# Mixture-of-experts token gathers: staging group cut from eight tiles to four, with the group's indirect gathers of tokens and those of first expert outputs issued one at a time

A Trainium2 kernel in raw Bass, reviewed for correctness before it was run.

## The reference

~~~python
import numpy as np
import jax
import jax.numpy as jnp
def _softmax(x, axis=-1):
    return jax.nn.softmax(x, axis=axis)
def _gelu(x):
    return jax.nn.gelu(x, approximate=True)
def _silu(x):
    return jax.nn.silu(x)
def _sigmoid(x):
    return jax.nn.sigmoid(x)
def _layernorm(x, axis=-1, eps=1e-05):
    m = jnp.mean(x, axis=axis, keepdims=True)
    v = jnp.var(x, axis=axis, keepdims=True)
    return (x - m) / jnp.sqrt(v + eps)
def _scatter_add(tgt, idx, src, axis=0):
    return tgt.at[idx].add(src)
def _segment_sum(src, seg, n):
    return jax.ops.segment_sum(src, seg, n)
kernel_name = 'mk_gnn_ffn_d1_gnn_r16_ef57d3'
def setup_inputs(seed: int=0):
    np.random.seed(seed)
    _w = jnp.asarray
    def _rec_inputs():
        import jax
        import jax.numpy as jnp
        _gk = jax.random.key(seed)
        x = -0.0003713 + 1 * jax.random.normal(jax.random.fold_in(_gk, 1), (3125, 256), jnp.float32)
        _s = jax.random.randint(jax.random.fold_in(_gk, 2), (25000,), 0, 3125, jnp.int32)
        _d = jax.random.randint(jax.random.fold_in(_gk, 3), (25000,), 0, 3125, jnp.int32)
        _loop = jnp.arange(3125, dtype=jnp.int32)
        src = jnp.concatenate([_s, _d, _loop])
        dst = jnp.concatenate([_d, _s, _loop])
        _o = jnp.argsort(dst, stable=True)
        src = src[_o]
        dst = dst[_o]
        edge_type_8 = jax.random.randint(jax.random.fold_in(_gk, 12), (53125,), 0, 8, jnp.int32)
        return (x, src, dst, edge_type_8)
    x, src, dst, edge_type_8 = _rec_inputs()
    def _L0_gnn_setup():
        import jax, jax.numpy as jnp
        import numpy as np
        NUM_NODES = 3125
        NUM_EDGES = 50000
        IN_DIM = 256
        OUT_DIM = 256
        NUM_RELATIONS = 8
        key = jax.random.key(seed)
        k1, k2, k3, k4 = jax.random.split(key, 4)
        node_repr = jax.random.normal(k1, (NUM_NODES, IN_DIM), dtype=jnp.float32)
        edge_index = jax.random.randint(k2, (2, NUM_EDGES), 0, NUM_NODES, dtype=jnp.int64)
        edge_types = jax.random.randint(k3, (NUM_EDGES,), 0, NUM_RELATIONS, dtype=jnp.int64)
        limit = float(np.sqrt(6.0 / (IN_DIM + OUT_DIM)))
        weight = jax.random.uniform(k4, (NUM_RELATIONS, OUT_DIM, IN_DIM), dtype=jnp.float32, minval=-limit, maxval=limit)
        bias = jnp.zeros((OUT_DIM,), dtype=jnp.float32)
        return {'node_repr': node_repr, 'weight': weight, 'bias': bias, 'edge_index': edge_index, 'edge_types': edge_types}
    _L0_gnn_all = _L0_gnn_setup()
    _L0_gnn_in = {k: v for k, v in _L0_gnn_all.items() if k in ('weight', 'bias')}
    del _L0_gnn_all
    def _L0_ffn_setup():
        import jax, jax.numpy as jnp
        import numpy as np
        D_MODEL = 256
        N_EXPERTS = 16
        HIDDEN = 512
        SCALE = 0.02
        key = jax.random.key(seed)
        ks = jax.random.split(key, 5)
        x = jax.random.normal(ks[0], (4, 512, D_MODEL), dtype=jnp.float32)
        gate_w = jax.random.normal(ks[1], (D_MODEL, N_EXPERTS), dtype=jnp.float32) * SCALE
        gate_b = jnp.zeros((N_EXPERTS,), dtype=jnp.float32)
        w1 = jax.random.normal(ks[2], (N_EXPERTS, D_MODEL, HIDDEN), dtype=jnp.float32) * SCALE
        w2 = jax.random.normal(ks[3], (N_EXPERTS, D_MODEL, HIDDEN), dtype=jnp.float32) * SCALE
        w3 = jax.random.normal(ks[4], (N_EXPERTS, HIDDEN, D_MODEL), dtype=jnp.float32) * SCALE
        return {'x': x, 'gate_w': gate_w, 'gate_b': gate_b, 'w1': w1, 'w2': w2, 'w3': w3}
    _L0_ffn_all = _L0_ffn_setup()
    _L0_ffn_in = {k: v for k, v in _L0_ffn_all.items() if k in ('gate_w', 'gate_b', 'w1', 'w2', 'w3')}
    del _L0_ffn_all
    return {'x': x, 'src': src, 'dst': dst, 'edge_type_8': edge_type_8, 'L0_gnn_weight': _L0_gnn_in['weight'], 'L0_gnn_bias': _L0_gnn_in['bias'], 'L0_ffn_gate_w': _L0_ffn_in['gate_w'], 'L0_ffn_gate_b': _L0_ffn_in['gate_b'], 'L0_ffn_w1': _L0_ffn_in['w1'], 'L0_ffn_w2': _L0_ffn_in['w2'], 'L0_ffn_w3': _L0_ffn_in['w3']}
def reference(x, src, dst, edge_type_8, L0_gnn_weight, L0_gnn_bias, L0_ffn_gate_w, L0_ffn_gate_b, L0_ffn_w1, L0_ffn_w2, L0_ffn_w3):
    import jax
    import jax.numpy as jnp
    def _L0_gnn_ref(node_repr, weight, bias, edge_index, edge_types):
        import jax, jax.numpy as jnp
        import numpy as np
        NUM_NODES = 3125
        NUM_EDGES = 50000
        IN_DIM = 256
        OUT_DIM = 256
        NUM_RELATIONS = 8
        h_all = jnp.einsum('ni,roi->rno', node_repr, weight)
        src, dst = (edge_index[0], edge_index[1])
        msgs = h_all[edge_types, src]
        messages = jax.ops.segment_sum(msgs, dst, num_segments=node_repr.shape[0])
        return messages + bias
    def _L0_ffn_ref(x, gate_w, gate_b, w1, w2, w3):
        import jax, jax.numpy as jnp
        import numpy as np
        D_MODEL = 256
        N_EXPERTS = 16
        HIDDEN = 512
        SCALE = 0.02
        n_experts = w1.shape[0]
        logits = jnp.einsum('bsd,de->bse', x, gate_w) + gate_b
        probs = jax.nn.softmax(logits, axis=-1)
        top_probs, top_idx = jax.lax.top_k(probs, 2)
        top_probs = top_probs / jnp.sum(top_probs, axis=-1, keepdims=True)
        dispatch = jnp.sum(jax.nn.one_hot(top_idx, n_experts, dtype=x.dtype) * top_probs[..., None], axis=-2)
        h1 = jnp.einsum('bsd,edh->bseh', x, w1)
        h2 = jnp.einsum('bsd,edh->bseh', x, w2)
        hidden = jax.nn.silu(h1) * h2
        expert_out = jnp.einsum('bseh,eho->bseo', hidden, w3)
        return jnp.einsum('bseo,bse->bso', expert_out, dispatch)
    edge_index = jnp.stack([src, dst])
    x = x + _L0_gnn_ref(_layernorm(x, axis=-1), L0_gnn_weight, L0_gnn_bias, edge_index, edge_type_8)
    x = x + _L0_ffn_ref(_layernorm(x, axis=-1)[None], L0_ffn_gate_w, L0_ffn_gate_b, L0_ffn_w1, L0_ffn_w2, L0_ffn_w3)[0]
    return x
_drawn_inputs = setup_inputs
def setup_inputs(seed=0):
    import zlib
    import numpy as np
    out = dict(_drawn_inputs(seed))
    spreads = {'L0_gnn_bias': (0.0, 0.34), 'L0_ffn_gate_b': (0.0, 0.8)}
    factors = {'L0_ffn_gate_w': 8.0, 'L0_ffn_w1': 8.0, 'L0_ffn_w2': 8.0, 'L0_ffn_w3': 8.0}
    for name, (base, spread) in spreads.items():
        noise = np.random.default_rng([zlib.crc32(name.encode()), seed]).standard_normal(out[name].shape)
        drawn = base * np.exp(spread * noise) if base else spread * noise
        out[name] = jnp.asarray(drawn.astype(out[name].dtype))
    for name, factor in factors.items():
        out[name] = (out[name] * factor).astype(out[name].dtype)
    return out
~~~

## The kernel before

This version passed the check below.

Parts that the change does not touch are left out, as marked.

~~~python
from contextlib import ExitStack
import concourse.bass as bass
from concourse import mybir
F32 = mybir.dt.float32
F32R = mybir.dt.float32r
F16 = mybir.dt.float16
I32 = mybir.dt.int32
ALU = mybir.AluOpType
ACT = mybir.ActivationFunctionType
AX = mybir.AxisListType
P = 128
NODES, DIM, RELS = 3125, 256, 8
EDGES = 53125
EXPERTS, HIDDEN = 16, 512
EPS = 1e-5
KT = DIM // P
HT = HIDDEN // P
TP = 125
TILES = NODES // TP
XN = 6
OWN_ROWS = (11, 13, 16, 18, 20, 22, 24)
LOAD = 5
X_LOADS = TILES // LOAD
SPREAD = ((0, 112), (112, TP))
CE = 125
CHUNKS = EDGES // CE
TC = CHUNKS // TILES
GROUPS = ((0, 3), (3, 6), (6, 9), (9, 12), (12, 15), (15, 17))
NG = len(GROUPS)
HALF = NG // 2
GC = 3
EQ, EJ = 85, CHUNKS // 85
HOT = NG
HOT_AHEAD = 3
WIN = 32
KEYS = WIN * RELS
SPAN = 280
MAX_OFF = SPAN - WIN
TK = TP * RELS
BK = SPAN * RELS
GEN_W = 5
GEN_N = TP // GEN_W
SCALE = 2.0 ** 11
LOWEST = -3.0e38
NEVER = -30000.0
RO = RELS * DIM
QW = 512
PAIRS = 2 * NODES
SLOT_TILES = (PAIRS + EXPERTS * P) // P
SLOTS = SLOT_TILES * P
DIRECT = 4
OCT = 8
HALF_OCT = OCT // 2
OCTS = -(-(SLOT_TILES + 2 - DIRECT) // OCT)
XS_TILES = OCTS * OCT
ZT = 7
W12 = 2 * KT * HIDDEN
W3 = HT * DIM
YR = 2 * (W12 + W3) // DIM
LAST_PAIRS = 2
FIRST_PART = 21
HOT_TILES = 18
MID_TOKEN = TILES // 2 * TP
E_STEP = 32
assert TP * TILES == NODES and CE * CHUNKS == EDGES and TC * TILES == CHUNKS and EQ * EJ == CHUNKS
assert GROUPS[-1][1] == TC and HALF == GC and SLOT_TILES % 2 == 0
assert 5 * TILES * EXPERTS + 3 * EXPERTS * EXPERTS <= 2 * KT * BK - 2 * (W12 + W3) and 2 * RO <= KT * BK and SPAN - TP >= P
def build(nc, x, src, dst, etype, w_rel, b_rel, gate_w, gate_b, w1, w2, w3, out):
    x_tab = nc.dram_tensor("x_tab", (NODES, 2 * DIM), F16, kind="Internal").ap()
    x2_tab = nc.dram_tensor("x2_tab", (NODES, DIM), F32, kind="Internal").ap()
    xs_tab = nc.dram_tensor("xs_tab", (XS_TILES * P, DIM), F32, kind="Internal").ap()
    y_tab = nc.dram_tensor("y_tab", (SLOTS, DIM), F32, kind="Internal").ap()
    with ExitStack() as ctx:
        def sb(name, shape, dt=F32):
            return ctx.enter_context(nc.sbuf_tensor(name, shape, dt))
        def sem(name):
            return ctx.enter_context(nc.semaphore(name))
# ... lines 78 to 84 left out
        limit = sb("limit", [P, 1])
        tile_i = sb("tile_i", [1, TILES, NG], I32)
        zero = sb("zero", [P, 1])
        eps = sb("eps", [P, 2])
        x_sb = sb("x_sb", [P, TILES, DIM])
        acc = sb("acc", [TP, TILES, DIM])
        bias = sb("bias", [P, DIM])
# ... lines 92 to 120 left out
        TG = [1, TILES, NG]
# ... lines 122 to 141 left out
        TE = [TP, TILES, EXPERTS]
        ET = [TP, EXPERTS, TILES]
# ... lines 144 to 157 left out
        EE = [TP, EXPERTS, EXPERTS]
# ... lines 159 to 162 left out
        counts = sb("counts", [TP, EXPERTS])
        n_i = sb("n_i", [TP, EXPERTS], I32)
        not_own = sb("not_own", [TP, EXPERTS])
        e_code = sb("e_code", [TP, EXPERTS])
        code_at = sb("code_at", [TP, 1])
        code_diag = sb("code_diag", [TP, SLOT_TILES], F16)
        code_row = sb("code_row", [TP, SLOT_TILES], F16)
        code = sb("code", [TP, 2, TILES], F16)
        value = sb("value", [TP, TILES])
# ... lines 172 to 176 left out
        order_f = sb("order_f", [1, EXPERTS])
        order = sb("order", [1, EXPERTS], I32)
        t_rank = sb("t_rank", [1, EXPERTS])
        upto = sb("upto", [1, 2, TILES])
        upto_i = sb("upto_i", [1, 2, TILES], I32)
        need = sb("need", [1, 2, TILES], I32)
        t_incl = sb("t_incl", [TP, EXPERTS])
        t_off = sb("t_off", [TP, EXPERTS])
        pos_f = sb("pos_f", [TP, 2, TILES])
        pos = sb("pos", [TP, 2, TILES], I32)
        token_i = sb("token_i", [P, 2 * TILES + 1], I32)
        lane = sb("lane", [TP, 1])
        high_i = sb("high_i", [TP, 2, TILES], I32)
        low_f = sb("low_f", [TP, 2, TILES])
        operands = sb("operands", [P, 2 * DIM + 2 * HIDDEN], F32R)
        xsT = operands[:, 0:2 * DIM].rearrange("p (h k n) -> p h k n", h=2, k=KT)
        hidT = operands[:, 2 * DIM:2 * DIM + 2 * HIDDEN].rearrange("p (h k n) -> p h k n", h=2, k=HT)
        hot_room = hot[0:TP, :, :, :].rearrange("p g c k -> p (g c k)")
        got_room = got[0:TP, :, :].rearrange("p c d -> p (c d)")
        got_hots = 2 * (TILES - HOT_TILES) * P
        slot_hot = got_room[:, got_hots:got_hots + 2 * TILES * SLOT_TILES].rearrange("p (n h) -> p n h", h=SLOT_TILES)
        token = sb("token", [P, XS_TILES + DIRECT], I32)
        first_idx = sb("first_idx", [P, DIRECT], I32)
        xs_ahead = sb("xs_ahead", [P, DIRECT - 2, DIM])
        oct_idx = sb("oct_idx", [P, OCT], I32)
        oct_f = sb("oct_f", [1, EXPERTS])
        oct_r = sb("oct_r", [1, EXPERTS], I32)
        oct_end = sb("oct_end", [1, EXPERTS], I32)
        xg = x_sb[:, 0:OCT, :]
        low_hi = sb("low_hi", [TP, 2, TILES])
        is_low = sb("is_low", [TP, 2, TILES])
        pos2 = sb("pos2", [P, 2, TILES], I32)
        wts2 = sb("wts2", [TP, 2, TILES])
        owner = sb("owner", [1, SLOT_TILES + 1], I32)
        t_end = sb("t_end", [1, EXPERTS], I32)
        half_f = sb("half_f", [1, 1])
        pairs_i = sb("pairs_i", [1, 1], I32)
        early_i = sb("early_i", [1, 1], I32)
        final = sb("final", [1, 1], I32)
        end_i = sb("end_i", [1, 1], I32)
        y1 = x_sb
        y2 = raw.rearrange("p s n -> p (s n)").rearrange("p (n d) -> p n d", d=DIM)
        gate, hid = ffn[:, 0:HIDDEN], ffn[:, HIDDEN:2 * HIDDEN]
        y_sb = ffn[:, 2 * HIDDEN:2 * HIDDEN + DIM]
        xs = ffn[:, 2 * HIDDEN + DIM:2 * HIDDEN + 3 * DIM].rearrange("p (s d) -> p s d", s=2)
        ps = ctx.enter_context(nc.psum_tensor("ps", [P, 8, QW], F32))
# ... lines 223 to 283 left out
        upto_kept = sem("upto_kept")
        code_spread = sem("code_spread")
        order_done = sem("order_done")
        own_summed = sem("own_summed")
        own_turned = sem("own_turned")
        owner_done = sem("owner_done")
        pos_done = sem("pos_done")
        pos2_done = sem("pos2_done")
        x2_stored = sem("x2_stored")
        inv_hots = sem("inv_hots")
        inv_summed = sem("inv_summed")
        token_done = sem("token_done")
        oct_ready = sem("oct_ready")
        oct_got = [sem(f"oct_got{n}") for n in range(2)]
        xs_stored = sem("xs_stored")
        raw_in = [sem(f"raw_in{k}") for k in range(2)]
        first_high = sem("first_high")
        silu_loaded = sem("silu_loaded")
        split_high = sem("split_high")
        split12 = sem("split12")
        split3 = sem("split3")
        slot_free = sem("slot_free")
        xs_first = [sem(f"xs_first{n}") for n in range(DIRECT)]
        xs_in = [sem(f"xs_in{n}") for n in range(2)]
        xs_turned = sem("xs_turned")
        xsT_high = sem("xsT_high")
# ... lines 310 to 319 left out
        y_stored = sem("y_stored")
        y_got = [sem(f"y_got{t}") for t in range(TILES)]
        part_done = sem("part_done")
        first_sum = sem("first_sum")
# ... lines 324 to 326 left out
        WIN_BANK, MSG_BANK, T_BANK, GATE_BANK = (0, 1, 2, 5, 6, 7), 3, 4, 4
        UP_BANK, XS_BANK, HID_BANK, Y_BANK = 0, 2, 3, 4
        SUM_BANK = (5, 6, 7, 0, 1, 2)
        CHOICE_STEPS = 6
        SWEEP_STEPS = 2 * CHOICE_STEPS + 7
        RANK_BANK, LATE_BANK, CODE_BANK, INV_BANK = 0, 2, 6, 5
        tab_stores = -(-SLOT_TILES // ZT)
        def bc(ap, shape, axis):
            return ap.unsqueeze(axis).to_broadcast(shape)
        def buffer(i, n0, n1):
            return sums[:, bass.ds(i % 2, 1), :, :, n0:n1].rearrange("p a k r n -> p (a k r) n")
        def low_hot(k, t):
            n = (t if t < HOT_TILES else t - HOT_TILES) * 2 + k
# ... lines 340 to 346 left out
        def _(sp):
# ... lines 348 to 366 left out
            for n in range(tab_stores):
                t0, t1 = n * ZT, min((n + 1) * ZT, SLOT_TILES)
                sp.wait_ge(moved_on, n + 2)
                sp.dma_start(y_tab[t0 * P:t1 * P, :].rearrange("(t p) d -> p t d", p=P),
                             ffn[:, 0:(t1 - t0) * DIM].rearrange("p (t d) -> p t d", d=DIM)).then_inc(tabs_zeroed, 16)
            def load_expert(i, k, e):
                for hbm, at, n in ((w1, 0, KT), (w2, W12 // 2, KT), (w3, W12, HT)):
                    cols = W3 if hbm is w3 else W12 // 2
                    place = raw[:, k, at:at + cols].rearrange("p (k n) -> p k n", k=n)
                    sp.dma_start(place, hbm[bass.ds(e, 1), :, :].rearrange("a (k p) n -> p (a k) n", p=P)).then_inc(raw_in[k], 16)
            sp.wait_ge(counts_ready, 5)
            visits = sp.value_load(n_visits[0:1, 0:1], min_val=TILES, max_val=TILES * TILES * GEN_W)
            most = TILES * TILES * GEN_W
            before = sp.snap(visits // most * (most - TILES), min_val=0, max_val=most - TILES)
            def store_x2(n):
# ... lines 382 to 385 left out
                for p0, p1 in SPREAD:
                    sp.dma_start(rows[p0:p1, :, :], x_sb[p0:p1, t0:t1, :]).then_inc(x2_stored, 16)
            for n in range(X_LOADS - 1):
                store_x2(n)
            sp.wait_ge(tail_clear, visits + 1)
            sp.sem_inc(tiles_begun, 1)
            sp.wait_ge(tile_summed, visits)
            sp.sem_inc(tiles_begun, 1)
            load_expert(0, 1, 1)
            sp.wait_ge(tile_summed, visits + 1)
            sp.sem_inc(tiles_begun, 1)
            load_expert(0, 0, 0)
            store_x2(X_LOADS - 1)
            def store_oct(q):
                for n in range(2):
                    sp.wait_ge(oct_got[n], (q + 1) * HALF_OCT * 16)
                    sp.sem_inc(tiles_begun, 1)
                    sp.dma_start(xs_tab[bass.ds((q * 2 + n) * HALF_OCT * P, HALF_OCT * P), :].rearrange("(t p) d -> p t d", p=P),
                                 xg[:, n * HALF_OCT:(n + 1) * HALF_OCT, :]).then_inc(xs_stored, 16)
                    sp.wait_ge(xs_stored, (q * 2 + n + 2) * 16)
                    sp.sem_inc(tiles_begun, 1)
            sp.sem_inc(xs_stored, 16)
            def load_next(e, k):
                sp.wait_ge(split12, e - 1)
                sp.wait_ge(split3, e - 1)
                sp.sem_inc(tiles_begun, 1)
                load_expert(e, k, sp.value_load(order[0:1, bass.ds(e, 1)], min_val=0, max_val=EXPERTS - 1))
            def store_octs(e):
                begin = sp.value_load(oct_end[0:1, bass.ds(e - 1, 1)], min_val=1, max_val=OCTS)
                end = sp.value_load(oct_end[0:1, bass.ds(e, 1)], min_val=1, max_val=OCTS)
                with sp.If(begin < end):
                    with sp.Fori(begin, end) as q:
                        store_oct(q)
            sp.wait_ge(order_done, 1)
            load_next(2, 0)
            store_oct(0)
            sp.wait_ge(owner_done, 4)
            with sp.Fori(1, EXPERTS // 2 - 1) as i:
                for k in range(2):
                    load_next(i * 2 + k + 1, 1 - k)
                    store_octs(i * 2 + k)
            load_next(EXPERTS - 1, 1)
            store_octs(EXPERTS - 2)
            store_octs(EXPERTS - 1)
            p0, p1 = SPREAD[0]
            for t in range(TILES):
                sp.wait_ge(out_ready, t + 1)
                sp.dma_start(out[t * TP + p0:t * TP + p1, :], acc[p0:p1, t, :]).then_inc(out_stored, 16)
            sp.wait_ge(out_stored, 2 * TILES * 16)
        @block.gpsimd
        def _(pool):
            nc.gpsimd.memset(ident[:, :], 0.0).then_inc(pool_const, 1)
            nc.gpsimd.memset(ones[:, :], 1.0).then_inc(pool_const, 1)
            nc.gpsimd.memset(ones_h[:, :], 1.0).then_inc(pool_const, 1)
            pool.wait_ge(pool_const, 3)
            nc.gpsimd.affine_select(out=ident[:, :], in_=ident[:, :], compare_op=ALU.not_equal, fill=1.0, base=0,
                                    pattern=[[-1, P]], channel_multiplier=1).then_inc(const_ready, 1)
            nc.gpsimd.affine_select(out=before[:, :], in_=ones_h[:, :], compare_op=ALU.is_gt, fill=0.0, base=0,
                                    pattern=[[1, P]], channel_multiplier=-1).then_inc(const_ready, 1)
            nc.gpsimd.iota(iota_i[:, :], pattern=[[1, KEYS]], base=0, channel_multiplier=0).then_inc(iota_ready, 1)
            nc.gpsimd.iota(tile_i[:, :, :], pattern=[[1, TILES], [0, NG]], base=0, channel_multiplier=0).then_inc(iota_ready, 1)
            nc.gpsimd.iota(token_i[:, 0:2 * TILES], pattern=[[0, 2], [1, TILES]], base=-(TILES // 2), channel_multiplier=0).then_inc(iota_ready, 1)
            nc.gpsimd.iota(token_i[:, 2 * TILES:], pattern=[[0, 1]], base=0, channel_multiplier=1).then_inc(iota_ready, 1)
            nc.gpsimd.memset(ffn[:, :], 0.0).then_inc(zeros_set, 1)
            nc.gpsimd.memset(logit[:, :, :], 0.0).then_inc(acc_init, 1)
            def gather_turn(n):
                for g, (c0, c1) in enumerate(GROUPS):
                    pool.wait_ge(idx_ready, n * NG + g + 1)
                    pool.sem_inc(gathers_begun, 1)
                    for c in range(c0, c1):
                        nc.gpsimd.indirect_dma_start(
                            got[:, c, :], None, x_tab,
                            bass.IndirectOffsetOnAxis(ap=idx[:, c:c + 1], axis=0)).then_inc(gathered[c], 16)
            for n in range(X_LOADS):
                pool.wait_ge(batch_moved[n], 4 * 16)
            gather_turn(0)
            pool.wait_ge(counts_ready, 5)
            visits = pool.value_load(n_visits[0:1, 0:1], min_val=TILES, max_val=TILES * TILES * GEN_W)
            with pool.Fori(1, visits) as n:
                gather_turn(n)
            def split_expert(i, k, used):
                e = i * 2 + k
                pool.wait_ge(raw_in[k], (i + 1) * 48)
                for n, (at, cols, free, from_one, done) in enumerate(((0, W12, up2_done, 0, split12), (W12, W3, y_done, 1, split3))):
                    pool.wait_ge(free, used + from_one)
                    pool.sem_inc(slot_free, 1)
                    pool.wait_ge(done, e)
                    pool.sem_inc(slot_free, 1)
                    whole = raw[:, k, at:at + cols]
                    high = part[:, 2 * k, at:at + cols]
                    nc.gpsimd.tensor_scalar(high, whole, 1.0, 0.0, ALU.mult, ALU.add).then_inc(split_high, 1)
                    pool.wait_ge(split_high, (e - 2) * 2 + n + 1)
                    nc.gpsimd.tensor_tensor(part[:, 2 * k + 1, at:at + cols], whole, high.bitcast(F32),
                                            ALU.subtract).then_inc(done, 1)
            def gather_oct(q):
                pool.wait_ge(xs_stored, (q * 2 + 1) * 16)
                pool.sem_inc(slot_free, 1)
                nc.gpsimd.tensor_copy(oct_idx[:, :], token[:, bass.ds(q * OCT + DIRECT, OCT)]).then_inc(oct_ready, 1)
                pool.wait_ge(oct_ready, q + 1)
                pool.sem_inc(slot_free, 1)
                for u in range(OCT):
                    nc.gpsimd.indirect_dma_start(
                        xg[:, u, :], None, x2_tab,
                        bass.IndirectOffsetOnAxis(ap=oct_idx[:, u:u + 1], axis=0)).then_inc(oct_got[u // HALF_OCT], 16)
            pool.wait_ge(token_done, 2)
            pool.wait_ge(tabs_zeroed, tab_stores * 16)
            pool.wait_ge(x2_stored, 2 * X_LOADS * 16)
            for u in range(DIRECT):
                nc.gpsimd.indirect_dma_start(
                    xs[:, u, :] if u < 2 else xs_ahead[:, u - 2, :], None, x2_tab,
                    bass.IndirectOffsetOnAxis(ap=first_idx[:, u:u + 1], axis=0)).then_inc(xs_first[u], 16)
            gather_oct(0)
            pool.wait_ge(owner_done, 4)
            with pool.Fori(1, EXPERTS // 2) as i:
                for k in range(2):
                    begin = pool.value_load(oct_end[0:1, bass.ds(i * 2 + k - 1, 1)], min_val=1, max_val=OCTS)
                    end = pool.value_load(oct_end[0:1, bass.ds(i * 2 + k, 1)], min_val=1, max_val=OCTS)
                    used = pool.value_load(t_end[0:1, bass.ds(i * 2 + k - 2, 1)], min_val=1, max_val=SLOT_TILES)
                    with pool.If(begin < end):
                        with pool.Fori(begin, end) as q:
                            gather_oct(q)
                    split_expert(i, k, used)
            pool.wait_ge(pos2_done, 1)
            last_oct = pool.value_load(oct_end[0:1, EXPERTS - 1:EXPERTS], min_val=1, max_val=OCTS)
            pool.wait_ge(xs_stored, (last_oct * 2 + 1) * 16)
            pool.sem_inc(slot_free, 1)
            def wait_stored(k, t):
                stored = pool.value_load(need[0:1, k, t:t + 1], min_val=16, max_val=(SLOT_TILES + 1) * 16)
                pool.wait_ge(y_stored, stored)
                pool.sem_inc(slot_free, 1)
            for t in range(TILES):
                if t % LOAD == 0:
                    wait_stored(0, t + LOAD - 1)
                nc.gpsimd.indirect_dma_start(
                    y1[:, t, :], None, y_tab,
                    bass.IndirectOffsetOnAxis(ap=pos2[:, 0, t:t + 1], axis=0)).then_inc(y_got[t], 16)
            pool.wait_ge(split12, EXPERTS)
            pool.wait_ge(split3, EXPERTS)
            for t in range(TILES):
                if t % LOAD == 0 and t < 2 * LOAD:
                    wait_stored(1, t + LOAD - 1)
                elif t >= 2 * LOAD:
                    wait_stored(1, t)
                pool.wait_ge(y_got[t], 16)
                if t >= YR:
                    pool.wait_ge(out_ready, t - YR + 1)
                nc.gpsimd.indirect_dma_start(
                    y2[:, t % YR, :], None, y_tab,
                    bass.IndirectOffsetOnAxis(ap=pos2[:, 1, t:t + 1], axis=0)).then_inc(y_got[t], 16)
        @block.scalar
        def _(act):
# ... lines 537 to 574 left out
            def keep_x2(v, i, b):
                tile = node_tile(i, b, single)
                act.wait_ge(xn2_ready, v + 1)
                nc.scalar.copy(x_sb[0:TP, bass.ds(tile, 1), :].rearrange("p a d -> p (a d)"), xn2[0:TP, :]).then_inc(x2_kept, 1)
                act.wait_ge(x2_turned, v + 2)
                act.wait_ge(gate_done, v + 1)
# ... lines 581 to 590 left out
            act.wait_ge(counts_ready, 5)
            tiles_n = act.value_load(n_tiles[0:1, 0:1], min_val=1, max_val=TILES)
            wins_n = act.value_load(n_wins[0:1, 0:1], min_val=1, max_val=GEN_W)
            single = act.value_load(single_i[0:1, 0:1], min_val=0, max_val=1)
            act.wait_ge(edges_done, 1)
            with act.Fori(0, tiles_n) as b:
# ... lines 597 to 618 left out
                act.wait_ge(raw_in[k], 48)
                nc.scalar.copy(part[:, 2 * k, :], raw[:, k, :]).then_inc(first_high, 1)
            first_weights(1)
            first_weights(0)
            act.wait_ge(shift_done, 1)
            nc.scalar.activation(wts[:, 1, :], top[:, 1, :], ACT.Exp).then_inc(exp_done, 1)
            act.wait_ge(ranks_done, 1)
            act.wait_ge(inv_hots, 1)
            nc.scalar.copy(upto_tile[:, 0:FIRST_PART - 1, :], rank_at[0:1, 1:, :]).then_inc(upto_kept, 1)
            nc.scalar.copy(upto_tile[:, FIRST_PART - 1:, :], late_at[0:1, :, :]).then_inc(upto_kept, 1)
            nc.scalar.activation(dev2[0:TP, :], mv2[0:TP, 1:2], ACT.Silu).then_inc(silu_loaded, 1)
            def load_xs(j, s):
                act.wait_ge(xs_stored, (j // HALF_OCT + 1) * 16)
                at = nc.s_assert_within(j - DIRECT, 0, XS_TILES - 1, skip_runtime_bounds_check_because="pairs are counted from 1")
                act.dma_start(xs[:, s, :], xs_tab[bass.ds(at * P, P), :]).then_inc(xs_in[s], 16)
            def high_xs(j, s, load=True):
                act.wait_ge(xs_turned, j + 1)
                nc.scalar.copy(xsT[:, 0, :, :], ps[:, XS_BANK, 0:DIM].rearrange("p (k n) -> p k n", k=KT)).then_inc(xsT_high, 1)
                if load:
                    load_xs(j + 2, s)
            def high_hid(j):
                act.wait_ge(hid_turned, j + 1)
                nc.scalar.copy(hidT[:, 0, :, :], ps[:, HID_BANK, :].rearrange("p (k n) -> p k n", k=HT)).then_inc(hidT_high, 1)
            def expert_tile(i, u, first=False, second=False, load=True):
                j = i * 2 + u
# ... lines 644 to 653 left out
            def store_y(j):
                act.wait_ge(y_ready, j + 2)
                act.dma_start(y_tab[bass.ds(j * P, P), :], y_sb).then_inc(y_stored, 16)
            act.wait_ge(owner_done, 3)
            act.sem_inc(tiles_begun, 1)
            final_j = act.value_load(final[0:1, 0:1], min_val=EXPERTS - 1, max_val=SLOT_TILES - 1)
            pairs = act.value_load(pairs_i[0:1, 0:1], min_val=EXPERTS // 2, max_val=SLOT_TILES // 2)
            early = act.value_load(early_i[0:1, 0:1], min_val=EXPERTS // 2 - LAST_PAIRS, max_val=SLOT_TILES // 2 - LAST_PAIRS)
            high_xs(0, 0, load=False)
            act.wait_ge(pos_done, 1)
# ... lines 664 to 693 left out
        def _(dve):
# ... lines 695 to 751 left out
            def edge_keys():
# ... lines 753 to 757 left out
                v.tensor_reduce(ends[:, 0, :], by_chunk, AX.X, ALU.min)
                v.tensor_reduce(ends[:, 1, :], by_chunk, AX.X, ALU.max).then_inc(edge_rows, 1)
            statistics(0)
            scales(0)
# ... lines 762 to 823 left out
            def one_hots(turn, g):
                for c in range(*GROUPS[g]):
                    v.tensor_scalar(hot[0:CE, g % HOT, c - GROUPS[g][0], :], key_row[0:CE, :], pass0[0:CE, 0:1],
                                    drel[0:CE, bass.ds(turn * TC + c, 1)], ALU.add, ALU.is_equal).then_inc(hot_ready, 1)
            def offsets(turn, half):
                return dve.value_load(packed_i[0:1, bass.ds(turn * 2 + half, 1)], min_val=0, max_val=2 ** 24 - 1)
            second_reg = dve.alloc_register("second_half")
            def add_window(v0, turn, g, w, i, offs):
# ... lines 832 to 839 left out
                v.tensor_tensor(window, window, ps[:, WIN_BANK[g], :].rearrange("p (q n) -> p q n", n=WIN), ALU.add).then_inc(win_added, 1)
                v.tensor_copy(idx[0:CE, c0:c1], gidx[0:CE, bass.ds((turn + 1) * TC + c0, c1 - c0)]).then_inc(idx_ready, 1)
            def buffer_moved(visit_now):
                dve.wait_ge(moved_on, visit_now + 1)
# ... lines 844 to 957 left out
            with dve.Fori(0, tiles_n) as b:
                with dve.Fori(0, wins_n) as w:
# ... lines 960 to 989 left out
                    v.memset(first_pass[:, :], 0.0)
                    v.tensor_scalar(pass0[:, :], pass0[:, :], float(GEN_N * RELS), None, ALU.add).then_inc(pass_ready, 1)
                    dve.wait_ge(pass_ready, b * GEN_W + w + 1)
            dve.wait_ge(logit_done, visits + 1)
# ... lines 994 to 1012 left out
            step(v.tensor_tensor(t_incl[:, :], t_off[:, :], n_tile[:, :], ALU.add))
            v.scalar_tensor_tensor(out=e_code[:, :], in0=iota[0:TP, 0:EXPERTS], scalar=float(-E_STEP), in1=t_off[:, :],
                                   op0=ALU.mult, op1=ALU.add)
            step(v.scalar_tensor_tensor(out=not_own[:, :], in0=t_incl[:, :], scalar=lane[:, 0:1], in1=own_p[:, :],
# ... lines 1017 to 1020 left out
            step(v.tensor_reduce(code_at[:, :], e_code[:, :], AX.X, ALU.add))
            v.tensor_scalar(code_diag[:, :], ident[0:TP, 0:SLOT_TILES], code_at[:, 0:1], None, ALU.mult).then_inc(own_summed, 1)
            lanes(FIRST_PART, TILES, step)
            dve.wait_ge(code_spread, 1)
            step(v.tensor_copy(code_row[:, :], ps[0:TP, CODE_BANK, 0:SLOT_TILES]))
            PAIR = [TP, TILES, SLOT_TILES]
            for k in range(2):
# ... lines 1028 to 1031 left out
            dve.wait_ge(inv_summed, 1)
            v.tensor_scalar(first_idx[:, :], ps[:, INV_BANK, 0:DIRECT], float(MID_TOKEN), None, ALU.add).then_inc(token_done, 1)
            v.tensor_scalar(token[:, 0:SLOT_TILES], ps[:, INV_BANK, 0:SLOT_TILES], float(MID_TOKEN), None, ALU.add).then_inc(token_done, 1)
            dve.wait_ge(own_turned, 1)
            v.tensor_scalar(owner[:, 0:SLOT_TILES], ps[0:1, UP_BANK + 1, 0:SLOT_TILES], -1.0, None, ALU.add).then_inc(owner_done, 1)
            step(v.tensor_reduce(half_f[:, :], t_incl[0:1, :], AX.X, ALU.max))
            step(v.tensor_scalar(end_i[:, :], half_f[:, :], 1.0, None, ALU.add))
            step(v.tensor_scalar(pairs_i[:, :], end_i[:, :], 1, None, ALU.logical_shift_right))
            step(v.tensor_copy(half_f[:, :], pairs_i[:, :]))
            v.tensor_scalar(early_i[:, :], half_f[:, :], float(-LAST_PAIRS), None, ALU.add)
            v.memset(owner[:, SLOT_TILES:], 0).then_inc(owner_done, 1)
            v.tensor_scalar(final[:, :], half_f[:, :], 2.0, -1.0, ALU.mult, ALU.add).then_inc(owner_done, 1)
            def split_first(k, which):
                dve.wait_ge(first_high, 2)
# ... lines 1046 to 1048 left out
            UP_PARTS, DOWN_PART = (0, W12, split12), (W12, W3, split3)
            split_first(0, (UP_PARTS,))
            dve.wait_ge(owner_done, 3)
            def positions():
                for hot_k in (hot1, hot2):
# ... lines 1054 to 1056 left out
                step(v.tensor_tensor(pos_f[:, :, :], pos_f[:, :, :], high_i[:, :, :], ALU.add))
                v.scalar_tensor_tensor(out=pos_f[:, :, :], in0=pos_f[:, :, :], scalar=float(P), in1=low_f[:, :, :],
                                       op0=ALU.mult, op1=ALU.add).then_inc(pos_done, 1)
                dve.wait_ge(pos_done, 1)
            SQUARE = [1, EXPERTS, EXPERTS]
            e_row = iota[0:1, 0:EXPERTS]
            def order_tables():
                dve.wait_ge(tail_clear, visits + 1)
                dve.sem_inc(stats2_begun, 1)
                step(v.tensor_reduce(rank[:, :], smaller[0:1, :, :], AX.X, ALU.add))
                step(v.tensor_tensor(same, bc(rank[:, :], SQUARE, 1), bc(e_row, SQUARE, 2), ALU.is_equal))
                step(v.tensor_tensor(below_1, same, bc(e_row, SQUARE, 1), ALU.mult))
                step(v.tensor_reduce(order_f[:, :], below_1, AX.X, ALU.add))
                v.tensor_copy(order[:, :], order_f[:, :]).then_inc(order_done, 1)
            def oct_tables():
                step(v.tensor_tensor(below_1, same, bc(t_incl[0:1, :], SQUARE, 1), ALU.mult))
                step(v.tensor_reduce(t_rank[:, :], below_1, AX.X, ALU.add))
                v.tensor_copy(t_end[:, :], t_rank[:, :])
                v.tensor_scalar(oct_f[:, EXPERTS - 1:], half_f[:, :], 2.0, float(OCT - DIRECT), ALU.mult, ALU.add)
                step(v.tensor_scalar(oct_f[:, 0:EXPERTS - 1], t_rank[:, 0:EXPERTS - 1], float(OCT - DIRECT), float(OCT), ALU.add, ALU.max))
                step(v.tensor_copy(oct_r[:, :], oct_f[:, :]))
                step(v.tensor_scalar(oct_end[:, :], oct_r[:, :], OCT.bit_length() - 1, None, ALU.logical_shift_right))
                v.memset(oct_end[:, 0:2], 1).then_inc(owner_done, 1)
            def low_xs(j):
                dve.wait_ge(xsT_high, j + 1)
                v.tensor_tensor(xsT[:, 1, :, :], ps[:, XS_BANK, 0:DIM].rearrange("p (k n) -> p k n", k=KT),
                                xsT[:, 0, :, :].bitcast(F32), ALU.subtract).then_inc(xsT_ready, 1)
            def copy_y(j):
                dve.wait_ge(y_done, j + 2)
                dve.wait_ge(y_stored, (j + 1) * 16)
                v.tensor_copy(y_sb, ps[:, Y_BANK, 0:DIM]).then_inc(y_ready, 1)
            def low_hid(j):
                dve.wait_ge(hidT_high, j + 1)
                v.tensor_tensor(hidT[:, 1, :, :], ps[:, HID_BANK, :].rearrange("p (k n) -> p k n", k=HT),
                                hidT[:, 0, :, :].bitcast(F32), ALU.subtract).then_inc(hidT_ready, 1)
            def expert_tile(i, u, first=False):
# ... lines 1093 to 1096 left out
                dve.wait_ge(up2_done, j + 1)
                dve.wait_ge(hid_turned, j)
                v.tensor_tensor(hid, gate, ps[:, UP_BANK + 1, :], ALU.mult).then_inc(hid_ready, 1)
                low_xs(j + 1)
                if not first:
                    copy_y(j - 1)
            final_j = dve.value_load(final[0:1, 0:1], min_val=0, max_val=SLOT_TILES - 1)
            pairs = dve.value_load(pairs_i[0:1, 0:1], min_val=EXPERTS // 2, max_val=SLOT_TILES // 2)
            low_xs(0)
            order_tables()
            positions()
            split_first(0, (DOWN_PART,))
            oct_tables()
            expert_tile(0, 0, first=True)
            split_first(1, (UP_PARTS, DOWN_PART))
            expert_tile(0, 1)
            dve.wait_ge(upto_kept, 2)
            TILE_ROW = [1, TILES, EXPERTS]
            for k in range(2):
                step(v.tensor_tensor(mine, upto_tile, bc(same[:, EXPERTS - 2 + k, :], TILE_ROW, 1), ALU.mult))
                step(v.tensor_reduce(upto[:, k, :], mine, AX.X, ALU.add))
            expert_tile(1, 0)
            v.tensor_tensor(low_hi[:, 0, :], pos_f[:, 0, :], pos_f[:, 1, :], ALU.min)
            v.tensor_tensor(low_hi[:, 1, :], pos_f[:, 0, :], pos_f[:, 1, :], ALU.max)
            step(v.tensor_tensor(is_low[:, 0, :], pos_f[:, 0, :], pos_f[:, 1, :], ALU.is_lt))
            step(v.tensor_scalar(is_low[:, 1, :], is_low[:, 0, :], -1.0, 1.0, ALU.mult, ALU.add))
# ... lines 1123 to 1130 left out
            expert_tile(1, 1)
            step(v.tensor_scalar(upto_i[:, :, :], upto[:, :, :], float(P - 1), None, ALU.add))
            step(v.tensor_scalar(upto_i[:, :, :], upto_i[:, :, :], P.bit_length() - 1, None, ALU.logical_shift_right))
            for k in range(2):
                step(v.tensor_scalar(upto[:, k, :], upto_i[:, k, :], t_rank[:, EXPERTS - 3 + k:EXPERTS - 2 + k], 1.0, ALU.add, ALU.add))
            step(v.tensor_scalar(need[:, :, :], upto[:, :, :], 16.0, None, ALU.mult))
            v.tensor_copy(pos2[0:TP, :, :], low_hi[:, :, :]).then_inc(pos2_done, 1)
            expert_tile(2, 0)
            expert_tile(2, 1)
            def add_first(t):
                dve.wait_ge(y_got[t], 16)
                dve.wait_ge(first_sum, t + 1)
                at = ps[0:TP, SUM_BANK[t % len(SUM_BANK)], 0:DIM]
# ... lines 1144 to 1148 left out
            def add_second(t):
                dve.wait_ge(part_done, t + 1)
                dve.wait_ge(y_got[t], 2 * 16)
                v.scalar_tensor_tensor(out=acc[:, t, :], in0=y2[0:TP, t % YR, :], scalar=wts2[:, 1, t:t + 1],
                                       in1=ps[0:TP, SUM_BANK[t % len(SUM_BANK)], 0:DIM], op0=ALU.mult, op1=ALU.add).then_inc(out_ready, 1)
# ... lines 1154 to 1163 left out
        def _(pe):
# ... lines 1165 to 1167 left out
            PE_ONLY = bass.OrderedEngineSet([pe.engine])
# ... lines 1169 to 1280 left out
            pe.wait_ge(own_summed, 1)
            mm(ps[0:TP, CODE_BANK, 0:SLOT_TILES], ones_h[0:TP, 0:TP], code_diag[:, :], start=True, stop=True).then_inc(code_spread, 1)
            nc.tensor.transpose(ps[0:1, UP_BANK + 1, 0:TP], own_at[:, 0:1], ident[0:TP, 0:TP]).then_inc(own_turned, 1)
            by_hots = ([(k, t) for k in range(2) for t in range(HOT_TILES)] + [(k, t) for k in range(2) for t in range(HOT_TILES, TILES)])
# ... lines 1285 to 1292 left out
            pe.wait_ge(upto_kept, 2)
            pe.wait_ge(owner_done, 3)
            def turn_xs(i, u, direct=False):
                if direct:
# ... lines 1297 to 1303 left out
            PARTS = ((0, 0), (0, 1), (1, 0))
# ... lines 1305 to 1366 left out
_INS = ["x", "src", "dst", "edge_type_8", "L0_gnn_weight", "L0_gnn_bias", "L0_ffn_gate_w", "L0_ffn_gate_b",
        "L0_ffn_w1", "L0_ffn_w2", "L0_ffn_w3"]
def kernel(**inputs):
# ... lines 1370 to 1374 left out
    for name in _INS:
        a = np.ascontiguousarray(inputs[name])
        arrays[f"in_{name}"] = a
        args.append(nc.dram_tensor(f"in_{name}", a.shape, mybir.dt.from_np(a.dtype), kind="ExternalInput").ap())
    out = nc.dram_tensor("out", (NODES, DIM), F32, kind="ExternalOutput").ap()
# ... lines 1380 to 1382 left out
~~~

## The change

The sorted token rows reach `xs_tab` through a small SBUF staging area, `xg`. The change shrinks that group from eight tiles to four, so each half stored is two tiles and fewer rows are prefetched ahead of the expert that needs them. GpSimd now waits for each indirect gather to land before issuing the next, both within a group of the token gather and in the first pass over `y_tab`. The group tables and the semaphore thresholds on SP, GpSimd, ScalarE and VectorE are restated in terms of `QUAD` and `HALF_QUAD`.

~~~diff
--- before.py
+++ after.py
@@ -48,12 +48,12 @@
 PAIRS = 2 * NODES
 SLOT_TILES = (PAIRS + EXPERTS * P) // P
 SLOTS = SLOT_TILES * P
 DIRECT = 4
-OCT = 8
-HALF_OCT = OCT // 2
-OCTS = -(-(SLOT_TILES + 2 - DIRECT) // OCT)
-XS_TILES = OCTS * OCT
+QUAD = 4
+HALF_QUAD = QUAD // 2
+QUADS = -(-(SLOT_TILES + 2 - DIRECT) // QUAD)
+XS_TILES = QUADS * QUAD
 ZT = 7
 W12 = 2 * KT * HIDDEN
 W3 = HT * DIM
 YR = 2 * (W12 + W3) // DIM
@@ -197,13 +197,13 @@
         slot_hot = got_room[:, got_hots:got_hots + 2 * TILES * SLOT_TILES].rearrange("p (n h) -> p n h", h=SLOT_TILES)
         token = sb("token", [P, XS_TILES + DIRECT], I32)
         first_idx = sb("first_idx", [P, DIRECT], I32)
         xs_ahead = sb("xs_ahead", [P, DIRECT - 2, DIM])
-        oct_idx = sb("oct_idx", [P, OCT], I32)
-        oct_f = sb("oct_f", [1, EXPERTS])
-        oct_r = sb("oct_r", [1, EXPERTS], I32)
-        oct_end = sb("oct_end", [1, EXPERTS], I32)
-        xg = x_sb[:, 0:OCT, :]
+        quad_idx = sb("quad_idx", [P, QUAD], I32)
+        quad_f = sb("quad_f", [1, EXPERTS])
+        quad_r = sb("quad_r", [1, EXPERTS], I32)
+        quad_end = sb("quad_end", [1, EXPERTS], I32)
+        xg = x_sb[:, 0:QUAD, :]
         low_hi = sb("low_hi", [TP, 2, TILES])
         is_low = sb("is_low", [TP, 2, TILES])
         pos2 = sb("pos2", [P, 2, TILES], I32)
         wts2 = sb("wts2", [TP, 2, TILES])
@@ -292,10 +292,10 @@
         x2_stored = sem("x2_stored")
         inv_hots = sem("inv_hots")
         inv_summed = sem("inv_summed")
         token_done = sem("token_done")
-        oct_ready = sem("oct_ready")
-        oct_got = [sem(f"oct_got{n}") for n in range(2)]
+        quad_ready = sem("quad_ready")
+        quad_got = [sem(f"quad_got{n}") for n in range(2)]
         xs_stored = sem("xs_stored")
         raw_in = [sem(f"raw_in{k}") for k in range(2)]
         first_high = sem("first_high")
         silu_loaded = sem("silu_loaded")
@@ -395,39 +395,39 @@
             sp.wait_ge(tile_summed, visits + 1)
             sp.sem_inc(tiles_begun, 1)
             load_expert(0, 0, 0)
             store_x2(X_LOADS - 1)
-            def store_oct(q):
+            def store_quad(q):
                 for n in range(2):
-                    sp.wait_ge(oct_got[n], (q + 1) * HALF_OCT * 16)
+                    sp.wait_ge(quad_got[n], (q + 1) * HALF_QUAD * 16)
                     sp.sem_inc(tiles_begun, 1)
-                    sp.dma_start(xs_tab[bass.ds((q * 2 + n) * HALF_OCT * P, HALF_OCT * P), :].rearrange("(t p) d -> p t d", p=P),
-                                 xg[:, n * HALF_OCT:(n + 1) * HALF_OCT, :]).then_inc(xs_stored, 16)
+                    sp.dma_start(xs_tab[bass.ds((q * 2 + n) * HALF_QUAD * P, HALF_QUAD * P), :].rearrange("(t p) d -> p t d", p=P),
+                                 xg[:, n * HALF_QUAD:(n + 1) * HALF_QUAD, :]).then_inc(xs_stored, 16)
                     sp.wait_ge(xs_stored, (q * 2 + n + 2) * 16)
                     sp.sem_inc(tiles_begun, 1)
             sp.sem_inc(xs_stored, 16)
             def load_next(e, k):
                 sp.wait_ge(split12, e - 1)
                 sp.wait_ge(split3, e - 1)
                 sp.sem_inc(tiles_begun, 1)
                 load_expert(e, k, sp.value_load(order[0:1, bass.ds(e, 1)], min_val=0, max_val=EXPERTS - 1))
-            def store_octs(e):
-                begin = sp.value_load(oct_end[0:1, bass.ds(e - 1, 1)], min_val=1, max_val=OCTS)
-                end = sp.value_load(oct_end[0:1, bass.ds(e, 1)], min_val=1, max_val=OCTS)
+            def store_quads(e):
+                begin = sp.value_load(quad_end[0:1, bass.ds(e - 1, 1)], min_val=1, max_val=QUADS)
+                end = sp.value_load(quad_end[0:1, bass.ds(e, 1)], min_val=1, max_val=QUADS)
                 with sp.If(begin < end):
                     with sp.Fori(begin, end) as q:
-                        store_oct(q)
+                        store_quad(q)
             sp.wait_ge(order_done, 1)
             load_next(2, 0)
-            store_oct(0)
+            store_quad(0)
             sp.wait_ge(owner_done, 4)
             with sp.Fori(1, EXPERTS // 2 - 1) as i:
                 for k in range(2):
                     load_next(i * 2 + k + 1, 1 - k)
-                    store_octs(i * 2 + k)
+                    store_quads(i * 2 + k)
             load_next(EXPERTS - 1, 1)
-            store_octs(EXPERTS - 2)
-            store_octs(EXPERTS - 1)
+            store_quads(EXPERTS - 2)
+            store_quads(EXPERTS - 1)
             p0, p1 = SPREAD[0]
             for t in range(TILES):
                 sp.wait_ge(out_ready, t + 1)
                 sp.dma_start(out[t * TP + p0:t * TP + p1, :], acc[p0:p1, t, :]).then_inc(out_stored, 16)
@@ -476,47 +476,53 @@
                     nc.gpsimd.tensor_scalar(high, whole, 1.0, 0.0, ALU.mult, ALU.add).then_inc(split_high, 1)
                     pool.wait_ge(split_high, (e - 2) * 2 + n + 1)
                     nc.gpsimd.tensor_tensor(part[:, 2 * k + 1, at:at + cols], whole, high.bitcast(F32),
                                             ALU.subtract).then_inc(done, 1)
-            def gather_oct(q):
+            def gather_quad(q):
                 pool.wait_ge(xs_stored, (q * 2 + 1) * 16)
                 pool.sem_inc(slot_free, 1)
-                nc.gpsimd.tensor_copy(oct_idx[:, :], token[:, bass.ds(q * OCT + DIRECT, OCT)]).then_inc(oct_ready, 1)
-                pool.wait_ge(oct_ready, q + 1)
+                nc.gpsimd.tensor_copy(quad_idx[:, :], token[:, bass.ds(q * QUAD + DIRECT, QUAD)]).then_inc(quad_ready, 1)
+                pool.wait_ge(quad_ready, q + 1)
                 pool.sem_inc(slot_free, 1)
-                for u in range(OCT):
+                for u in range(QUAD):
+                    if u:
+                        n = u - 1
+                        pool.wait_ge(quad_got[n // HALF_QUAD], q * HALF_QUAD * 16 + (n % HALF_QUAD + 1) * 16)
+                        pool.sem_inc(slot_free, 1)
                     nc.gpsimd.indirect_dma_start(
                         xg[:, u, :], None, x2_tab,
-                        bass.IndirectOffsetOnAxis(ap=oct_idx[:, u:u + 1], axis=0)).then_inc(oct_got[u // HALF_OCT], 16)
+                        bass.IndirectOffsetOnAxis(ap=quad_idx[:, u:u + 1], axis=0)).then_inc(quad_got[u // HALF_QUAD], 16)
             pool.wait_ge(token_done, 2)
             pool.wait_ge(tabs_zeroed, tab_stores * 16)
             pool.wait_ge(x2_stored, 2 * X_LOADS * 16)
             for u in range(DIRECT):
                 nc.gpsimd.indirect_dma_start(
                     xs[:, u, :] if u < 2 else xs_ahead[:, u - 2, :], None, x2_tab,
                     bass.IndirectOffsetOnAxis(ap=first_idx[:, u:u + 1], axis=0)).then_inc(xs_first[u], 16)
-            gather_oct(0)
+            gather_quad(0)
             pool.wait_ge(owner_done, 4)
             with pool.Fori(1, EXPERTS // 2) as i:
                 for k in range(2):
-                    begin = pool.value_load(oct_end[0:1, bass.ds(i * 2 + k - 1, 1)], min_val=1, max_val=OCTS)
-                    end = pool.value_load(oct_end[0:1, bass.ds(i * 2 + k, 1)], min_val=1, max_val=OCTS)
+                    begin = pool.value_load(quad_end[0:1, bass.ds(i * 2 + k - 1, 1)], min_val=1, max_val=QUADS)
+                    end = pool.value_load(quad_end[0:1, bass.ds(i * 2 + k, 1)], min_val=1, max_val=QUADS)
                     used = pool.value_load(t_end[0:1, bass.ds(i * 2 + k - 2, 1)], min_val=1, max_val=SLOT_TILES)
                     with pool.If(begin < end):
                         with pool.Fori(begin, end) as q:
-                            gather_oct(q)
+                            gather_quad(q)
                     split_expert(i, k, used)
             pool.wait_ge(pos2_done, 1)
-            last_oct = pool.value_load(oct_end[0:1, EXPERTS - 1:EXPERTS], min_val=1, max_val=OCTS)
-            pool.wait_ge(xs_stored, (last_oct * 2 + 1) * 16)
+            last_quad = pool.value_load(quad_end[0:1, EXPERTS - 1:EXPERTS], min_val=1, max_val=QUADS)
+            pool.wait_ge(xs_stored, (last_quad * 2 + 1) * 16)
             pool.sem_inc(slot_free, 1)
             def wait_stored(k, t):
                 stored = pool.value_load(need[0:1, k, t:t + 1], min_val=16, max_val=(SLOT_TILES + 1) * 16)
                 pool.wait_ge(y_stored, stored)
                 pool.sem_inc(slot_free, 1)
             for t in range(TILES):
                 if t % LOAD == 0:
                     wait_stored(0, t + LOAD - 1)
+                if t:
+                    pool.wait_ge(y_got[t - 1], 16)
                 nc.gpsimd.indirect_dma_start(
                     y1[:, t, :], None, y_tab,
                     bass.IndirectOffsetOnAxis(ap=pos2[:, 0, t:t + 1], axis=0)).then_inc(y_got[t], 16)
             pool.wait_ge(split12, EXPERTS)
@@ -627,9 +633,9 @@
             nc.scalar.copy(upto_tile[:, 0:FIRST_PART - 1, :], rank_at[0:1, 1:, :]).then_inc(upto_kept, 1)
             nc.scalar.copy(upto_tile[:, FIRST_PART - 1:, :], late_at[0:1, :, :]).then_inc(upto_kept, 1)
             nc.scalar.activation(dev2[0:TP, :], mv2[0:TP, 1:2], ACT.Silu).then_inc(silu_loaded, 1)
             def load_xs(j, s):
-                act.wait_ge(xs_stored, (j // HALF_OCT + 1) * 16)
+                act.wait_ge(xs_stored, (j // HALF_QUAD + 2 - DIRECT // HALF_QUAD) * 16)
                 at = nc.s_assert_within(j - DIRECT, 0, XS_TILES - 1, skip_runtime_bounds_check_because="pairs are counted from 1")
                 act.dma_start(xs[:, s, :], xs_tab[bass.ds(at * P, P), :]).then_inc(xs_in[s], 16)
             def high_xs(j, s, load=True):
                 act.wait_ge(xs_turned, j + 1)
@@ -1067,17 +1073,17 @@
                 step(v.tensor_tensor(same, bc(rank[:, :], SQUARE, 1), bc(e_row, SQUARE, 2), ALU.is_equal))
                 step(v.tensor_tensor(below_1, same, bc(e_row, SQUARE, 1), ALU.mult))
                 step(v.tensor_reduce(order_f[:, :], below_1, AX.X, ALU.add))
                 v.tensor_copy(order[:, :], order_f[:, :]).then_inc(order_done, 1)
-            def oct_tables():
+            def quad_tables():
                 step(v.tensor_tensor(below_1, same, bc(t_incl[0:1, :], SQUARE, 1), ALU.mult))
                 step(v.tensor_reduce(t_rank[:, :], below_1, AX.X, ALU.add))
                 v.tensor_copy(t_end[:, :], t_rank[:, :])
-                v.tensor_scalar(oct_f[:, EXPERTS - 1:], half_f[:, :], 2.0, float(OCT - DIRECT), ALU.mult, ALU.add)
-                step(v.tensor_scalar(oct_f[:, 0:EXPERTS - 1], t_rank[:, 0:EXPERTS - 1], float(OCT - DIRECT), float(OCT), ALU.add, ALU.max))
-                step(v.tensor_copy(oct_r[:, :], oct_f[:, :]))
-                step(v.tensor_scalar(oct_end[:, :], oct_r[:, :], OCT.bit_length() - 1, None, ALU.logical_shift_right))
-                v.memset(oct_end[:, 0:2], 1).then_inc(owner_done, 1)
+                v.tensor_scalar(quad_f[:, EXPERTS - 1:], half_f[:, :], 2.0, float(QUAD - DIRECT), ALU.mult, ALU.add)
+                step(v.tensor_scalar(quad_f[:, 0:EXPERTS - 1], t_rank[:, 0:EXPERTS - 1], float(QUAD - DIRECT), float(QUAD), ALU.add, ALU.max))
+                step(v.tensor_copy(quad_r[:, :], quad_f[:, :]))
+                step(v.tensor_scalar(quad_end[:, :], quad_r[:, :], QUAD.bit_length() - 1, None, ALU.logical_shift_right))
+                v.memset(quad_end[:, 0:2], 1).then_inc(owner_done, 1)
             def low_xs(j):
                 dve.wait_ge(xsT_high, j + 1)
                 v.tensor_tensor(xsT[:, 1, :, :], ps[:, XS_BANK, 0:DIM].rearrange("p (k n) -> p k n", k=KT),
                                 xsT[:, 0, :, :].bitcast(F32), ALU.subtract).then_inc(xsT_ready, 1)
@@ -1105,9 +1111,9 @@
             low_xs(0)
             order_tables()
             positions()
             split_first(0, (DOWN_PART,))
-            oct_tables()
+            quad_tables()
             expert_tile(0, 0, first=True)
             split_first(1, (UP_PARTS, DOWN_PART))
             expert_tile(0, 1)
             dve.wait_ge(upto_kept, 2)
~~~

## The check

The check is the build for the chip, then a run in the instruction-level simulator with its race detector on. The run must end, and the outputs must be finite and agree with the reference within bounds. The ways it can end:

A. it passes
B. a data race: two accesses to the same memory (SBUF, PSUM or DRAM) that nothing orders, a PSUM bank conflict among them
C. a semaphore race: a wait that different increments can meet, or an increment or clear that is not ordered with a wait and can change what the wait sees
D. deadlock or hang: instructions wait on each other for ever, whether the build finds the cycle, the simulator stops, or the run times out
E. NaN or inf turns up in an output or on the way
F. wrong values: finite, but they differ from the reference by more than the check allows
G. a read of memory that was never written or still holds another tile's data, or an access out of bounds
H. the build refuses the kernel: no space, an operand or instruction that the hardware rules do not allow, or a check of the builder such as low-precision accumulation
I. the chip stops the program with an error

## The review, before the run

**Sizes.** `SLOT_TILES` is 8298 // 128 = 64. `QUADS` is ceil(62 / 4) = 16, so `XS_TILES` is 64 as before. `token` keeps 68 columns and `xs_tab` keeps its size. The last possible group, q = 15, reads token columns 64 to 67 and writes xs tiles 60 to 63. Both are in range, and the old group 7 reached the same ends.

**`xs_stored`.** The base is 16 from `sp.sem_inc(xs_stored, 16)`. Store (q, n) raises it to (2q+n+2)·16, and SP waits for exactly that before the next store, so one store is in flight at a time. `gather_quad(q)` waits for (2q+1)·16, which means every earlier half is stored and `xg` and `quad_idx` are free. The final wait `(last_quad * 2 + 1) * 16` follows the same rule.

**`load_xs`.** Tile j sits at xs tile j−4, in half h = j//2 − 2. It is ready at (h+2)·16 = (j//2)·16. The new expression gives j//2 + 2 − 4//2 = j//2, which is exact. For j = 4 it is 32, the first store.

**`quad_got`.** Each group adds 32 to each semaphore. Before u = 1, 2 and 3 GpSimd waits for `quad_got[0]` at 32q+16, `quad_got[0]` at 32q+32 and `quad_got[1]` at 32q+16. Only already issued gathers can meet these. SP waits for 32(q+1). The next group's increments cannot start until SP has passed that wait and its store has landed. No wait has two possible causes.

**`y_got`.** The new wait on `y_got[t - 1]` at 16 can only be met by the first-pass gather, because the second pass is issued later by the same engine. VectorE's thresholds of 16 and 32 are untouched. A wait placed directly before an indirect DMA already appears in the second pass.

**`x_sb` reuse.** Tiles 4 to 7 leave the staging area. The first-pass `y1` gathers overwrite them, and GpSimd has already waited for `x2_stored`. Tiles 0 to 3 are covered by the final `xs_stored` wait.

**Tables.** `quad_end` is max(t, 4) >> 2, and the last entry is 2·pairs >> 2. The shift is `QUAD.bit_length() - 1` = 2. With p pairs, the last entry gives at least 2p−2 xs tiles, covering slot tiles through 2p+1. That is the two-tile lookahead in the `QUADS` formula. Values stay within 1 to 16 and do not decrease. Forcing entries 0 and 1 to 1 is consistent, because GpSimd and SP both start expert 2 from group 1.

**Deadlock, the least trusted place.** `split_expert` for rank e waits until the tiles through t[e−2] have finished, while ScalarE may block in `load_xs` on lookahead tiles. At that point the groups below `quad_end[e]` can all be stored. SP's `load_next(e+1)` needs only the split of e−1, which precedes GpSimd's gathers for e.

In the worst alignment, t[e] = 4m+3, coverage is 4+4m slot tiles, so indices reach t[e]. The old octets had the same worst case: t+4 = 8m+7 also covers t+1 tiles. Finishing tile t[e−2]−1 appears to need lookahead to about t[e−2]+2. Two experts of at least one tile each supply that. The scheme prefetches less on average, but its guaranteed bound has not moved. The omitted ScalarE body could look one tile further, which would only matter for two adjacent one-tile experts.

At the start, four direct tiles and group 0 cover tiles 0 to 7. SP reaches group 1 after `split_first(1, ...)`, which needs only the first tiles.

**Other points.**
- The extra `slot_free` increments are harmless. The old count was data-dependent already, and no wait in the kernel relies on it.
- Register expressions on GpSimd grow by a few per group. They have the same form as the existing ones.
- The arithmetic on the data is unchanged. Only grouping and issue timing differ.
- The omitted lines might still name an old constant, but the rename looks complete in everything shown.

Chances: A 0.83, B 0.03, C 0.03, D 0.05, E 0.005, F 0.02, G 0.01, H 0.02, I 0.005.

Forecast: A

## The result

The version passed the check. It also gave the right result on a Trainium2 chip.

## Why

The change regroups and paces transfers and leaves the arithmetic on data alone. It therefore needs every threshold to have moved with the group size, every new wait to be met, and the smaller staging area still to feed ScalarE in time.

**Staging tiles and `quad_idx`.** SP stores half n only after `sp.wait_ge(quad_got[n], (q + 1) * HALF_QUAD * 16)`. That is 32(q+1), the full count of that half's two gathers in every group so far. GpSimd starts group q only after `pool.wait_ge(xs_stored, (q * 2 + 1) * 16)`. The base is 16, and each earlier group adds 32, so this means every earlier half has landed in `xs_tab`. Neither `xg` nor `quad_idx` is overwritten while a transfer still reads it. SP's early store of half 0 does not touch the tiles still being gathered for half 1.

**ScalarE's read of `xs_tab`.** Slot tile j is xs tile j−4, in half j//2−2, which has landed at (j//2)·16. The new line, `(j // HALF_QUAD + 2 - DIRECT // HALF_QUAD) * 16`, gives exactly that.
- A threshold one step lower would let j = 4 pass at 16, which `sp.sem_inc(xs_stored, 16)` supplies before any store. That would be an unordered read of DRAM.
- Keeping the old `+ 1` with the new half would ask for (j//2+1)·16, one half too many. With an odd number p of pairs, the total reached is p·16. A load of slot tile 2p+1 would then wait for (p+1)·16 for ever. Whether the last trips issue that load is in lines left out. Neither slip was run.

**The new waits.** Before u = 1, 2 and 3 the counts are 32q+16 and 32q+32 on `quad_got[0]`, then 32q+16 on `quad_got[1]`. Only one gather that counts on these semaphores is in flight each time (the four direct gathers count on `xs_first`), so no partial count of a second gather can meet a wait. `y_got[t - 1]` at 16 belongs to the first pass, since GpSimd issues the second pass later. These waits order no shared bytes: each gather has its own destination tile, and the readers keep their own full counts. They can only delay.

**Progress.** On GpSimd, the gathers for expert e stand before `split_expert(i, k, used)` for e. On SP, `load_next` for e+1 stands before `store_quads` for e and needs only the split of e−1, which GpSimd did earlier (for e = 2 it is VectorE's `split_first(1, ...)`). While GpSimd waits in the split of e for tiles of expert e−2, SP can therefore store every group below `quad_end[e]`.

Those groups (for e up to 14 and t[e] of 4 or more; otherwise no fewer) cover slot tiles through 4·(t[e]//4)+3, which is at least t[e]. At t[e] = 4m+3 it is exactly t[e]. The old tables had the same minimum, at t[e] = 8m+3. If each expert has at least one tile, t[e] ≥ t[e−2]+2, which matches the lookahead the printed lines suggest. A shift left at 3 would have about halved the table entries; this was not run.

**Ends of the tables.** `QUADS` is 16, `XS_TILES` stays 64, and group 15 reads token columns 64 to 67 of 68. The last old group ended at the same column.

**Not settled.** ScalarE's exact lookahead is in lines left out, so the margin is inferred. The pass shows that the waits did no harm on the inputs checked. It does not show that they were needed, because the version before also passed the check. Other expert loads were not shown being run.

## On a chip

This version was run on a Trainium2 chip and gave the right result. Nothing shown says that the simulator checks whether queued indirect transfers on the GpSimd queue fit the descriptor room: the Trainium skill's page on debugging hangs names too many descriptors for the SBUF carveout as a cause of hangs. Nothing shown says whether the earlier, unpaced gathers came near that limit.

## The review in hindsight

The forecast was right. Two steps decided it. The first was the exact recomputation of the ScalarE threshold: "The new expression gives j//2 + 2 − 4//2 = j//2, which is exact". The second was the comparison of worst alignments: "its guaranteed bound has not moved". That comparison turned a vague worry about less prefetch into a number that was also the old version's bound. Whether the checked inputs ever reached that bound, before or after, is not shown.

One sentence needs the paragraph around it. "which would only matter for two adjacent one-tile experts" is said of the worst alignment named there, so t[e] must also have remainder 3 modulo 4. With any other remainder the coverage is at least one tile longer. The old version had the same exposure at remainder 3 modulo 8; remainder 7 modulo 8 is newly exposed, which the review did not say.

The review also did not say that the new waits guard no data. Each gather writes its own tile, and SP and VectorE wait for full counts, so the risks those waits added were blocking and a wait that different increments could meet, and the review checked for the second.

## What to carry to other kernels

When a staging group changes size, recompute each threshold as base plus completed stores at the first index, the last index and the worst remainder; a formula with a hidden offset may not survive a plain rename. For progress, compare the guaranteed minimum of prefetch before and after rather than the average, and hold it against the lookahead the consumer needs, since an earlier pass does not show that the old minimum was ever reached. When waits are added only to pace transfers, check that each can be met by work already issued and by nothing else.
